# A change to a kernel

A Trainium2 kernel in raw Bass. Each change is traced through the code before it is run; then its result is given, and at the end why.

## The inputs

The reference program's inputs, by name, type and shape:

~~~text
x: float32 [10000, 512]
src: int32 [2500]
dst: int32 [2500]
edge_attr_8: float32 [2500, 8]
edge_weight: float32 [2500]
node_vec: float32 [10000]
L0_gnn_ln_g: float32 [512]
L0_gnn_ln_b: float32 [512]
L0_gnn_Wq: float32 [512, 512]
L0_gnn_bq: float32 [512]
L0_gnn_Wk: float32 [512, 512]
L0_gnn_bk: float32 [512]
L0_gnn_Wv: float32 [512, 512]
L0_gnn_bv: float32 [512]
L0_gnn_W1: float32 [512, 512]
L0_gnn_b1: float32 [512]
L0_gnn_W2: float32 [512, 512]
L0_gnn_b2: float32 [512]
L0_ffn_Wr: float32 [512, 4]
L0_ffn_br: float32 [4]
L0_ffn_Wgate: float32 [4, 512, 4]
L0_ffn_bgate: float32 [4, 4]
L0_ffn_W1: float32 [16, 512, 32]
L0_ffn_W3: float32 [16, 512, 32]
L0_ffn_W2: float32 [16, 32, 512]
L1_gnn_W0_1: float32 [512, 512]
L1_gnn_W1_1: float32 [512, 512]
L1_gnn_b1: float32 [512]
L1_gnn_W0_2: float32 [512, 512]
L1_gnn_W1_2: float32 [512, 512]
L1_gnn_b2: float32 [512]
L1_ffn_router_w: float32 [512, 8]
L1_ffn_w1: float32 [8, 512, 32]
L1_ffn_b1: float32 [8, 32]
L1_ffn_w2: float32 [8, 32, 512]
L1_ffn_b2: float32 [8, 512]
L1_ffn_gamma: float32 [8, 512]
L1_ffn_beta: float32 [8, 512]
~~~

## The kernel

This version passes the check below. Parts that the changes do not touch are left out, as marked.

~~~python
from contextlib import ExitStack
import concourse.bass as bass
from concourse import mybir
F32 = mybir.dt.float32
F32R = mybir.dt.float32r
BF16 = mybir.dt.bfloat16
I32 = mybir.dt.int32
ALU = mybir.AluOpType
ACT = mybir.ActivationFunctionType
X_AXIS = mybir.AxisListType.X
P = 128
D = 512
KC = D // P
N = 10000
NG = 20
T = 4
GR = T * P
NT = NG * T
NPAD = NG * GR
E = 2500
ET = 20
EG = ET // T
EP = ET * P
HEADS = 8
HD = D // HEADS
NO_SLOT = 1 << 20
REC_S = 12
# ... lines 28 to 42 left out
def hold(eng):
    eng.nop(nofuse=True)
class Steps:
    def __init__(self, eng, sem, base=0):
        self.eng, self.sem, self.base, self.n = eng, sem, base, 0
# ... lines 48 to 51 left out
    def settle(self):
        self.eng.wait_ge(self.sem, self.base + self.n)
# ... lines 54 to 61 left out
    def sb(self, name, shape, dt=F32):
        return self.stack.enter_context(self.nc.sbuf_tensor(f"{self.tag}_{name}", shape, dt, side=self.side))
    def ps(self, name):
        return self.stack.enter_context(self.nc.psum_tensor(f"{self.tag}_{name}", [P, D], F32))
    def sem(self, name):
        self.sems.append(self.nc.alloc_semaphore(name=f"{self.tag}_{name}"))
        return self.sems[-1]
# ... lines 69 to 72 left out
def sort_phase(nc, a, k):
    with ExitStack() as stack:
        c = Core(nc, stack, "sort")
        raw = {x: c.sb(f"raw_{x}", [P, EP], I32) for x in "sd"}
        row = {x: c.sb(f"row_{x}", [P, EP]) for x in "sd"}
        col_i = {x: c.sb(f"col_i_{x}", [P, ET], I32) for x in "sd"}
# ... lines 79 to 84 left out
        mask = {e: c.sb(f"mask_{e}", [P, 4, EP], BF16) for e in ("dve", "act")}
        ones = c.sb("ones", [P, 1], BF16)
        one = c.sb("one", [1, 1])
        rank_row = {x: c.sb(f"rank_row_{x}", [1, EP]) for x in "sd"}
        rank = {x: c.sb(f"rank_{x}", [P, ET], I32) for x in "sd"}
# ... lines 90 to 96 stand in the diff
        rec_in, rec_made = c.sem("rec_in"), c.sem("rec_made")
        dve, act = c.sem("dve"), c.sem("act")
        mask_made = {e: c.sem(f"mask_made_{e}") for e in ("dve", "act")}
        mask_used = {e: c.sem(f"mask_used_{e}") for e in ("dve", "act")}
        maker = ["act" if j % 5 in (1, 3) else "dve" for j in range(ET)]
# ... lines 102 to 107 left out
        tails_made, stored, scattered = c.sem("tails_made"), c.sem("stored"), c.sem("scattered")
        block = stack.enter_context(nc.Block())
        @block.sync
        def _(sp):
            for x in "sd":
                sp.dma_start(raw[x][:], a[f"key_{x}"].broadcast_to([P, EP])).then_inc(keys_in, 16)
# ... lines 114 to 124 stand in the diff
            pool.memset(tri[:], 0.5).then_inc(tri_made, 1)
            pool.wait_ge(tri_made, 1)
# ... lines 127 to 132 stand in the diff
                               base=0, pattern=[[-1, P]], channel_multiplier=1).then_inc(tri_made, 1)
            r = Steps(pool, rec_made)
            r(pool.memset(rec["s"][:, :, 2 + HEADS:REC_S], 0))
            r(pool.memset(rec["d"][:, :, 3:REC_D], 0))
            pool.wait_ge(keys_in, 64)
# ... lines 138 to 144 left out
            for n, (x, out) in enumerate((("s", k.rec_s), ("d", k.rec_d))):
                pool.wait_ge(rank_made, n + 1)
                for t in range(ET):
                    pool.indirect_dma_start(out[:, :], bass.IndirectOffsetOnAxis(ap=rank[x][:, t:t + 1], axis=0),
                                            rec[x][:, t, :], None, bounds_check=EP - 1,
                                            oob_is_err=False).then_inc(scattered, 16)
            pool.wait_ge(scattered, 2 * ET * 16)
        def mask_pieces(j):
            return (0, j * P), (j * P + P, EP), (j * P, j * P + P)
        @block.vector
        def _(v):
# ... lines 156 to 168 left out
            for x in "sd":
                s(v.tensor_tensor(diag[x][:], row[x][:].rearrange("p (t n) -> p t n", n=P),
                                  tri[:].unsqueeze(1).broadcast_to([P, ET, P]), ALU.add))
            s.settle()
            assert s.n == 14
            def masks(x):
                for j in range(ET):
# ... lines 176 to 180 left out
                    before, after, own = mask_pieces(j)
# ... lines 182 to 186 left out
                    if after[0] < EP:
                        v.tensor_scalar(m[:, after[0]:after[1]], row[x][:, after[0]:after[1]], key, 2.0,
                                        ALU.is_ge, ALU.mult)
                    v.tensor_scalar(m[:, own[0]:own[1]], diag[x][:, j, :], key, 2.0,
                                    ALU.is_gt, ALU.mult).then_inc(mask_made["dve"], 1)
            def ranks(n, x):
                v.wait_ge(mask_used[maker[-1]], made_before(x, ET, maker[-1]))
                for m in range(EP // D):
# ... lines 195 to 206 left out
        def _(act_):
            act_.wait_ge(dve, 14)
            for x in "sd":
                for j in range(ET):
# ... lines 211 to 214 left out
                    before, after, own = mask_pieces(j)
                    if n >= 4:
                        act_.wait_ge(mask_used["act"], n - 3)
                    if before[1]:
                        act_.activation(m[:, before[0]:before[1]], row[x][:, before[0]:before[1]],
                                        ACT.Sign, bias=lower[x][:, j:j + 1])
                    if after[0] < EP:
                        act_.activation(m[:, after[0]:after[1]], row[x][:, after[0]:after[1]],
                                        ACT.Sign, bias=upper[x][:, j:j + 1])
                    act_.activation(m[:, own[0]:own[1]], diag[x][:, j, :], ACT.Sign,
                                    bias=middle[x][:, j:j + 1]).then_inc(mask_made["act"], 1)
        @block.tensor
        def _(pe):
            pe.wait_ge(dve, 2)
            for n, x in enumerate("sd"):
                if n:
                    pe.wait_ge(row_made, 5)
                for j in range(ET):
# ... lines 233 to 235 left out
                    for m in range(EP // D):
# ... lines 237 to 246 left out
def edge_columns(v, s, key, next_key, places, flag, slot_at):
# ... lines 248 to 251 left out
    s.link(v.tensor_scalar(places[:, 2 * ET:3 * ET], places[:, 2 * ET:3 * ET], NT, None, ALU.mult))
# ... lines 253 to 255 left out
def attention_phase(nc, a, k):
    with ExitStack() as stack:
# ... lines 258 to 262 left out
        bias_in = c.sb("bias_in", [P, 3, KC])
        bias = c.sb("bias", [P, 3, KC])
# ... lines 265 to 276 left out
        with ExitStack() as inner:
            ci = Core(nc, inner, "prep")
            stage = [ci.sb(f"stage{n}", [P, KC, D]) for n in range(2)]
            next_key = {x: ci.sb(f"next_key_{x}", [P, ET], I32) for x in "sd"}
            places = ci.sb("places", [P, 3 * ET], I32)
            slot_at = {x: ci.sb(f"slot_at_{x}", [P, ET], I32) for x in "sd"}
            own_place = ci.sb("own_place", [P, ET], I32)
# ... lines 284 to 301 left out
            def _(sp):
                for x, t, w in (("s", k.rec_s, REC_S), ("d", k.rec_d, REC_D)):
                    sp.dma_start(rec[x][:], t[0:EP, :].rearrange("(t p) w -> p t w", p=P)).then_inc(recs_in, 16)
                    kk = 0 if x == "s" else 1
                    with nc.allow_non_contiguous_dma(reason="one word of each record"):
                        sp.dma_start(next_key[x][:], t[1:EP + 1, kk:kk + 1].rearrange("(t p) w -> p (t w)", p=P))\
# ... lines 308 to 310 left out
                for n, s in enumerate(("bq", "bk", "bv")):
                    sp.dma_start(bias_in[:, n, :], a[s]).then_inc(small_in, 16)
# ... lines 313 to 319 left out
                for x in "sd":
                    sp.dma_start(k.slot[x][:], k.slots[x].rearrange("(p n) o -> p (n o)", p=P)).then_inc(slots_in, 16)
                sp.wait_ge(slots_in, 32)
            @block.gpsimd
            def _(pool):
                s = Steps(pool, made)
                s(pool.iota(own_place[:], pattern=[[P, ET]], base=0, channel_multiplier=1))
# ... lines 327 to 334 left out
                s.link(pool.affine_select(out=headsel[:], in_=headsel[:], compare_op=ALU.is_ge, fill=0.0, base=0,
                                          pattern=[[P, KC], [-HD, HEADS]], channel_multiplier=1))
                s.link(pool.affine_select(out=headsel[:], in_=headsel[:], compare_op=ALU.is_ge, fill=0.0, base=HD - 1,
                                          pattern=[[-P, KC], [HD, HEADS]], channel_multiplier=-1))
                s.link(pool.affine_select(out=headsel2[:], in_=headsel2[:], compare_op=ALU.is_ge, fill=0.0, base=0,
                                          pattern=[[1, D]], channel_multiplier=-HD))
                s.link(pool.affine_select(out=headsel2[:], in_=headsel2[:], compare_op=ALU.is_ge, fill=0.0,
                                          base=HD - 1, pattern=[[-1, D]], channel_multiplier=HD))
                for n, x in enumerate("sd"):
                    pool.wait_ge(chain, 8 * (n + 1))
                    for t in range(ET):
                        pool.indirect_dma_start(k.slots[x][:, :],
                                                bass.IndirectOffsetOnAxis(ap=slot_at[x][:, t:t + 1], axis=0),
                                                own_place[:, t:t + 1], None, bounds_check=NPAD - 1,
                                                oob_is_err=False).then_inc(slots_out, 16)
            @block.vector
            def _(v):
# ... lines 352 to 356 left out
                for kc in range(KC):
                    s(v.tensor_copy(b1_wide[:, kc, :], b1_col[:, kc:kc + 1].broadcast_to([P, P])))
# ... lines 359 to 363 left out
                for i in range(2 * EG):
                    if i >= 2:
                        v.wait_ge(diagonal_summed, i - 1)
                    v.tensor_tensor(flag_diag[:, i % 2], k.ident[:].unsqueeze(1).broadcast_to([P, T, P]),
                                    flag["sd"[i // EG]][:, (i % EG) * T:(i % EG) * T + T].unsqueeze(2)
                                    .broadcast_to([P, T, P]), ALU.mult).then_inc(diagonal_made, 1)
# ... lines 370 to 439 left out
def project_edges(nc, a, k, stack, hi, lo, bias, headsel, scores, value):
# ... lines 441 to 458 left out
    at_made = c.sem("at_made")
# ... lines 460 to 471 left out
    def gather(pool, g, x):
# ... lines 473 to 475 left out
        pool.tensor_copy(at[x][:], k.rec["s"][:, ds(4 * g, T), n]).then_inc(at_made, 1)
        pool.wait_ge(at_made, 3 * g + n + 1)
        hold(pool)
        for t in range(T):
            pool.indirect_dma_start(rows[x][:, t, :], None, a["x"][:, :],
                                    bass.IndirectOffsetOnAxis(ap=at[x][:, t:t + 1], axis=0),
                                    bounds_check=NPAD - 1, oob_is_err=False).then_inc(rows_in[x][t], 16)
# ... lines 483 to 487 left out
    def _(pool):
        def body(g):
# ... lines 490 to 494 left out
            pool.tensor_copy(attr[:], k.rec["s"][:, ds(4 * g, T), 2:10].bitcast(F32)).then_inc(at_made, 1)
# ... lines 496 to 584 left out
    def _(act_):
# ... lines 586 to 591 left out
        def body(g, last):
# ... lines 593 to 605 left out
            for cc in range(KC):
# ... lines 607 to 609 left out
                act_.activation(value[:, cc, ds(g * GR + 1, GR)], pp[cc % 2][:], ACT.Identity,
                                bias=bias[:, 2, cc:cc + 1]).then_inc(v_out, 1)
# ... lines 612 to 628 left out
    def _(pe):
# ... lines 630 to 637 left out
        def body(g, last_group):
# ... lines 639 to 648 left out
            pe.wait_ge(at_made, 3 * g + 3)
# ... lines 650 to 681 left out
def aggregate_values(nc, a, k, stack, hi, lo, headsel2, scores, value):
# ... lines 683 to 689 left out
    po = [c.ps(f"po{n}") for n in range(2)]
    chain, exp_done, att_ready = c.sem("chain"), c.sem("exp_done"), c.sem("att_ready")
    spread, weighted, summed, hi_made, lo_made = (c.sem(n) for n in ("spread", "weighted", "summed", "hi_made", "lo_made"))
    row_done, row_out = c.sem("row_done"), c.sem("row_out")
    stored = [c.sem(f"stored{n}") for n in range(2)]
# ... lines 695 to 697 left out
    def _(v):
# ... lines 699 to 710 left out
        def scan(g, cc):
# ... lines 712 to 715 left out
            v.tensor_tensor_scan(cols, same[:, ds(g * GR, GR)], cols, value[:, cc, ds(g * GR, 1)],
                                 ALU.mult, ALU.add).then_inc(summed, 1)
# ... lines 718 to 721 left out
        def body(g, last):
            for t in range(T):
# ... lines 724 to 726 left out
                v.wait_ge(stored[t % 2], 32 * g + 16 * (t // 2) + 16)
                v.tensor_tensor(out[:, t % 2, :], po[t % 2][:], k.b12[:], ALU.add).then_inc(row_out, 1)
# ... lines 729 to 739 left out
    def _(act_):
        act_.wait_ge(chain, 4)
        act_.activation(expo[:], scores[:], ACT.Exp).then_inc(exp_done, 1)
        with act_.Fori(0, EG) as g:
            for cc in range(KC):
                act_.wait_ge(summed, 4 * g + cc + 1)
                if cc == 0:
                    act_.wait_ge(row_out, 4 * g + 2)
                act_.activation(ah[:, cc, :], value[:, cc, ds(g * GR + 1, GR)], ACT.Copy).then_inc(hi_made, 1)
    @block.tensor
    def _(pe):
# ... lines 751 to 757 left out
        def body(g, last):
            if not last:
                spread_weights(g + 1)
            for t in range(T):
                pe.wait_ge(row_out, 4 * g + t + 1)
# ... lines 763 to 774 left out
    def _(sp):
        for n in range(2):
            sp.sem_inc(stored[n], 16)
        sp.sem_inc(row_out, 2)
        with sp.Fori(0, EG) as g:
            for t in range(T):
                sp.wait_ge(row_out, 4 * g + t + 3)
                sp.dma_start(k.values[ds(g * GR + t * P, P), :], out[:, t % 2, :]).then_inc(stored[t % 2], 16)
        for n in range(2):
            sp.wait_ge(stored[n], 16 + 16 * ET // 2)
def chunks(source):
    return source.rearrange("(c p) n -> p c n", p=P)
def dense0_phase(nc, a, k):
    with ExitStack() as stack:
# ... lines 789 to 808 left out
        before = c.sb("before", [P, 4, 4])
# ... lines 810 to 812 left out
        NS = T * SETS
# ... lines 814 to 819 left out
        pa, pc, po = ([c.ps(f"{n}{i}") for i in range(2)] for n in ("pa", "pc", "po"))
# ... lines 821 to 825 left out
        consts, routed_in = c.sem("consts"), c.sem("routed_in")
# ... lines 827 to 832 left out
        at_made, val_made = c.sem("at_made"), c.sem("val_made")
# ... lines 834 to 856 left out
        def _(sp):
            sp.sem_inc(y_out[0], 16)
            sp.sem_inc(y_out[1], 16)
            sp.dma_start(rbias[:], a["e_br"].broadcast_to([P, SETS * 4])).then_inc(routed_in, 16)
# ... lines 861 to 886 left out
            for n in range(2):
                sp.wait_ge(y_out[n], 16 + 16 * NT // 2)
        @block.gpsimd
        def _(pool):
# ... lines 891 to 895 left out
            s(pool.affine_select(out=before[:], in_=before[:], compare_op=ALU.is_gt, fill=0.0, base=0,
                                 pattern=[[1, 4], [-1, 4]], channel_multiplier=0))
            for m, off in ((expert, 0), (expert2, EXPERTS0 * HID1)):
                s.link(pool.affine_select(out=m[:], in_=m[:], compare_op=ALU.is_ge, fill=0.0, base=off,
                                          pattern=[[1, D]], channel_multiplier=-HID1))
                s.link(pool.affine_select(out=m[:], in_=m[:], compare_op=ALU.is_ge, fill=0.0,
                                          base=HID1 - 1 - off, pattern=[[-1, D]], channel_multiplier=HID1))
# ... lines 903 to 905 left out
            def gather(g, t):
                if t == 0:
                    pool.wait_ge(x1_made, 4 * g + 4)
                    hold(pool)
                    pool.tensor_copy(at[:], k.slot["s"][:, ds(T * g, T)]).then_inc(at_made, 1)
                pool.tensor_tensor(val[:, t, :], k.b12[:], k.zeros[:], ALU.add).then_inc(val_made, 1)
                pool.wait_ge(val_made, 4 * g + t + 1)
                pool.wait_ge(at_made, g + 1)
                hold(pool)
                pool.indirect_dma_start(val[:, t, :], None, k.values[:, :],
                                        bass.IndirectOffsetOnAxis(ap=at[:, t:t + 1], axis=0),
                                        bounds_check=EP - 1, oob_is_err=False).then_inc(val_in[t], 16)
# ... lines 918 to 984 left out
        def _(v):
            v.sem_inc(hidden, 2)
            v.sem_inc(x2_made, 2)
            v.wait_ge(consts, 8)
            v.tensor_tensor(expert_r[:], expert[:], expert2[:], ALU.add).then_inc(consts, 1)
            for part in wr:
                v.memset(part[:, :, SETS * 4:P].bitcast(F32), 0.0).then_inc(consts, 1)
            v.memset(parts[:, :, 2 * EXPERTS0:P].bitcast(F32), 0.0).then_inc(consts, 1)
# ... lines 993 to 1032 left out
            def back(g, u, t):
                v.wait_ge(down_done, 4 * g + t + 1 + 4)
                v.tensor_tensor(x[u][:, t, :], x[u][:, t, :], po[t % 2][:], ALU.add).then_inc(x2_made, 1)
# ... lines 1036 to 1047 left out
            def routing(g, between):
# ... lines 1049 to 1065 left out
                own = prob[:].unsqueeze(3).broadcast_to([P, NS, 4, 4])
# ... lines 1067 to 1145 left out
        def _(act_):
# ... lines 1147 to 1149 left out
            def norm0(g, u, t):
                if t == 0:
                    act_.wait_ge(shift_made[0], 2 * g + 2)
                act_.activation(x[u][:, t, :], x[u][:, t, :], ACT.Identity, bias=shift[0][:, t:t + 1],
                                scale=gain[:, t:t + 1]).then_inc(x0_normed, 1)
            def norm1(g, u):
                act_.wait_ge(shift_made[1], g + 1)
                for t in range(T):
                    act_.wait_ge(turned, 4 * g + t + 1)
                    act_.activation(xf[:, t, :], x[u][:, t, :], ACT.Identity, bias=shift[1][:, t:t + 1],
# ... lines 1160 to 1182 left out
            def finish(g, u, t):
# ... lines 1184 to 1186 left out
                act_.activation(y[:, t % 2, :], x[u][:, t, :], ACT.Identity, bias=shift[2][:, t:t + 1],
# ... lines 1188 to 1245 left out
        def _(pe):
# ... lines 1247 to 1249 left out
            pe.wait_ge(consts, 12)
# ... lines 1251 to 1271 left out
            def up(g, n, cc, name, out, done):
# ... lines 1273 to 1278 left out
                last.then_inc(done, 1)
# ... lines 1280 to 1287 left out
            def down(g, t, ccs):
                sl = slice(t * P, t * P + P)
                for cc in ccs:
# ... lines 1291 to 1293 left out
                    last = split3(pe, po[t % 2][:], (hh[:, cc, sl], hl[:, cc, sl]),
# ... lines 1295 to 1332 left out
            for t in range(T):
                turn(0, t, True)
            pe.wait_ge(weight_low[3], 1)
            logits(0, 0)
            turn_logits(0)
# ... lines 1338 to 1344 stand in the diff
        stage = [c.sb(f"stage{n}", [P, KC, D]) for n in range(len(jobs))]
        loaded = [c.sem(f"loaded{n}") for n in range(len(jobs))]
        weight_high, weight_low = c.sem("weight_high"), c.sem("weight_low")
        at = c.sb("at", [P, T], I32)
        weights = c.sb("weights", [P, T])
        rows = c.sb("rows", [P, T, D])
# ... lines 1351 to 1356 stand in the diff
        rows_in = [c.sem(f"rows_in{t}") for t in range(T)]
# ... lines 1358 to 1363 stand in the diff
        def _(pool):
            with pool.Fori(0, EG) as g:
                pool.wait_ge(scaled, 4 * g + 4)
                hold(pool)
                pool.tensor_copy(at[:], k.rec["d"][:, ds(T * g, T), 0]).then_inc(at_made, 1)
                pool.tensor_copy(weights[:], k.rec["d"][:, ds(T * g, T), 2].bitcast(F32)).then_inc(at_made, 1)
                pool.wait_ge(at_made, 2 * g + 2)
                for t in range(T):
                    pool.wait_ge(turned, 4 * g + t + 1)
                    hold(pool)
                    pool.indirect_dma_start(rows[:, t, :], None, source[:, :],
                                            bass.IndirectOffsetOnAxis(ap=at[:, t:t + 1], axis=0),
                                            bounds_check=NPAD - 1, oob_is_err=False).then_inc(rows_in[t], 16)
# ... lines 1377 to 1382 stand in the diff
        @block.scalar
        def _(act_):
            act_.sem_inc(row_out, 2)
            act_.sem_inc(scaled, 4)
            def scale(g, t):
                act_.wait_ge(rows_in[t], 16 * g + 16)
                act_.wait_ge(at_made, 2 * g + 2)
                act_.activation(rows[:, t, :], rows[:, t, :], ACT.Copy, scale=weights[:, t:t + 1]).then_inc(scaled, 1)
            def high(g, t):
                act_.wait_ge(summed, 4 * g + t + 1 + 4)
                act_.wait_ge(done, 4 * g + t + 1)
# ... lines 1394 to 1406 left out
            def split_high(n):
                act_.wait_ge(loaded[n], 16)
                act_.activation(jobs[n][1][:], stage[n][:], ACT.Copy).then_inc(weight_high, 1)
# ... lines 1410 to 1417 left out
            for n in range(1, len(jobs)):
# ... lines 1419 to 1421 left out
        def _(v):
            v.sem_inc(lo_made, 4)
            v.memset(sums[:], 0.0).then_inc(summed, 4)
            if beside:
                beside.zeros(v)
            def split_low(n):
# ... lines 1428 to 1434 stand in the diff
                    v.wait_ge(summed, 4 * g + t + 4)
                    v.wait_ge(lo_made, 4 * g + t + 1)
                    hold(v)
                    for kc in range(KC):
                        own = slice(kc * P, kc * P + P)
                        last = v.tensor_tensor_scan(sums[:, t, own], same[:, ds(g * GR + t * P, P)], ptr[t % 2][:, own],
                                                    sums[:, (t - 1) % T, kc * P + P - 1:kc * P + P], ALU.mult, ALU.add)
                    last.then_inc(summed, 1)
# ... lines 1443 to 1448 stand in the diff
            if beside:
                beside.arithmetic(v)
        @block.tensor
        def _(pe):
            pe.sem_inc(turned, 4)
            pe.sem_inc(done, 2)
            def turn(g, t):
                pe.wait_ge(scaled, 4 * g + t + 1 + 4)
                pe.wait_ge(summed, 4 * g + t - 1 + 4)
                for kc in range(KC):
                    own = slice(kc * P, kc * P + P)
                    last = pe.transpose(ptr[t % 2][:, own], rows[:, t, own], k.ident[:])
                last.then_inc(turned, 1)
            def product(g, t):
                pe.wait_ge(lo_made, 4 * g + t + 1 + 4)
                pe.wait_ge(row_out, 4 * g + t + 1)
                for kc in range(KC):
                    own = slice(kc * P, kc * P + P)
                    last = split3(pe, po[t % 2][:], (sh[:, t % 2, own], sl[:, t % 2, own]),
                                  (weight[0][:, kc, :], weight[1][:, kc, :]), kc == 0, kc == KC - 1)
                last.then_inc(done, 1)
# ... lines 1470 to 1481 left out
            body(EG - 1, True)
            if beside:
                beside.products(pe)
        @block.sync
# ... lines 1486 to 1493 stand in the diff
                for t in range(T):
                    sp.wait_ge(row_out, 4 * g + t + 3)
# ... lines 1496 to 1512 stand in the diff
        pty, pth, p1, p2 = ([c.ps(f"{n}{i}") for i in range(2)] for n in ("pty", "pth", "p1", "p2"))
# ... lines 1514 to 1521 stand in the diff
            c.sem(n) for n in ("h_turned", "hh_made", "hl_made", "two_done", "own_made"))
        block = stack.enter_context(nc.Block())
        @block.sync
        def _(sp):
            for t in range(T):
                sp.sem_inc(h_out[t], 16)
# ... lines 1528 to 1535 stand in the diff
            def store_h(g, t):
                sp.wait_ge(h_made, 4 * g + t + 1)
                sp.dma_start(k.h[ds(g * GR + t * P, P), :], h[:, t, :]).then_inc(h_out[t], 16)
            def store_own(g, t):
                sp.wait_ge(own_made, 4 * g + t + 1 + 2)
                sp.dma_start(k.own[ds(g * GR + t * P, P), :], own[:, t % 2, :]).then_inc(own_out[t % 2], 16)
# ... lines 1542 to 1556 left out
            for n in range(2):
                sp.wait_ge(own_out[n], 16 + 32 * NG)
        @block.gpsimd
        def _(pool):
            with pool.Fori(0, NG) as g:
# ... lines 1562 to 1575 stand in the diff
            return (g, t - 1) if t else (g - 1, T - 1)
        def low(v, g, t, bank, hi, lo, made, ready):
            v.wait_ge(ready, 4 * g + t + 1)
            v.tensor_tensor(lo[:, t % 2, :], bank[t % 2][:], hi[:, t % 2, :].bitcast(F32), ALU.subtract)\
             .then_inc(made, 1)
        @block.vector
# ... lines 1582 to 1592 stand in the diff
                    low(v, *nxt(g, t), pty, yh, yl, yl_made, yh_made)
                if behind >= 1:
                    low(v, *prv(g, t), pth, hh, hl, hl_made, hh_made)
                if behind >= 2:
                    own_term(*prv(*prv(g, t)))
                v.wait_ge(one_done, 4 * g + t + 1)
# ... lines 1599 to 1610 stand in the diff
                    if t == 1:
                        v.wait_ge(own_made, 4 * g + 2)
                        hold(v)
                        v.tensor_copy(dg2[:], diag[:, ds(T * g, T)]).then_inc(dg_made, 1)
                        v.wait_ge(dg_made, 2 * g + 2)
# ... lines 1616 to 1623 left out
            v.wait_ge(own_made, NT + 2)
        @block.scalar
        def _(act_):
# ... lines 1627 to 1629 left out
            def step(g, t, first=False, last=False):
# ... lines 1631 to 1636 left out
                act_.wait_ge(summed, 4 * g + t + 1 + 4)
# ... lines 1638 to 1649 left out
        def _(pe):
            pe.sem_inc(y_turned, 4)
            def turn(bank, src, t, done):
# ... lines 1653 to 1655 left out
                last.then_inc(done, 1)
            def product(bank, hi, lo, name, t, done):
# ... lines 1658 to 1661 left out
                last.then_inc(done, 1)
# ... lines 1663 to 1667 left out
            def product_y(g, t, wait=True):
                pe.wait_ge(yl_made, 4 * g + t + 1)
                if wait:
                    pe.wait_ge(summed, 4 * g + t - 1 + 4)
                product(p1, yh, yl, "w01", t, one_done)
# ... lines 1673 to 1677 left out
            def product_h(g, t, wait=True):
# ... lines 1679 to 1681 left out
                product(p2, hh, hl, "w02", t, two_done)
# ... lines 1683 to 1705 left out
def expert_weights(nc, a, k, c, ci, x):
# ... lines 1707 to 1731 left out
    arrived, chain, consts, turned, gram_done, square_done, zeroed = (
        ci.sem(n) for n in ("arrived", "chain", "consts", "turned", "gram_done", "square_done", "zeroed"))
# ... lines 1734 to 1736 left out
    def loads(sp):
        sp.dma_start(w1[:], chunks(a["f_w1"])).then_inc(arrived, 16)
        sp.dma_start(w2[:], chunks(a["f_w2"])).then_inc(arrived, 16)
# ... lines 1740 to 1742 left out
        for e in range(EXPERTS1):
            at = slice((e % per) * HID1, (e % per + 1) * HID1)
            for t, n in ((b2r, "f_b2"), (gr, "f_gamma")):
                sp.dma_start(t[at, e // per, :], a[n][e:e + 1, :].broadcast_to([HID1, D])).then_inc(arrived, 16)
# ... lines 1747 to 1753 left out
    def constants(pool):
        s = Steps(pool, consts)
# ... lines 1756 to 1758 left out
        def band(m, base, pattern, mult, width):
            s.link(pool.affine_select(out=m, in_=m, compare_op=ALU.is_ge, fill=0.0, base=base,
                                      pattern=pattern, channel_multiplier=mult))
            s.link(pool.affine_select(out=m, in_=m, compare_op=ALU.is_ge, fill=0.0, base=width - 1 - base,
                                      pattern=[[-q, n] for q, n in pattern], channel_multiplier=-mult))
# ... lines 1764 to 1769 left out
        s(pool.affine_select(out=x.earlier[:], in_=x.earlier[:], compare_op=ALU.is_gt, fill=0.0, base=0,
                             pattern=[[1, EXPERTS1], [-1, EXPERTS1]], channel_multiplier=0))
# ... lines 1772 to 1774 left out
    def arithmetic(v):
        s = Steps(v, chain)
        v.wait_ge(consts, 20)
# ... lines 1778 to 1858 left out
def message2_phase(nc, a, k, keep):
    with ExitStack() as stack:
# ... lines 1861 to 1863 left out
        beside = expert_weights(nc, a, k, Core(nc, keep, "ex", side="right"), c, ex)
        messages(nc, k, "msg2", k.h, [(chunks(a["g_w12"]), *w12)], k.message2, beside)
    return ex
def dense1_phase(nc, a, k, ex, out):
    with ExitStack() as stack:
# ... lines 1869 to 1871 left out
        own, msg = (c.sb(n, [P, T, D]) for n in ("own", "msg"))
# ... lines 1873 to 1898 left out
        consts = c.sem("consts")
        y_in = [[c.sem(f"y_in{u}{t}") for t in range(T)] for u in range(XS)]
        own_in, msg_in, out_done = ([c.sem(f"{n}{t}") for t in range(T)] for n in ("own_in", "msg_in", "out_done"))
        at_made, msg_made, added, relu_done, halved_low, halved_high, affine = (
            c.sem(n) for n in ("at_made", "msg_made", "added", "relu_done", "halved_low", "halved_high",
# ... lines 1904 to 1925 left out
        def _(sp):
            def load_y(g, u, t):
                sp.dma_start(x3[u][:, t, :], k.y[ds(g * GR + t * P, P), :]).then_inc(y_in[u][t], 16)
            def load_own(g, t):
                sp.wait_ge(added, 4 * g + t + 1)
                sp.dma_start(own[:, t, :], k.own[ds(g * GR + t * P, P), :]).then_inc(own_in[t], 16)
# ... lines 1932 to 1959 left out
        def _(pool):
            def gather(g):
# ... lines 1962 to 1964 left out
                pool.tensor_copy(at[:], k.slot["d"][:, ds(T * g, T)]).then_inc(at_made, 1)
                pool.memset(msg[:], 0.0).then_inc(msg_made, 1)
                pool.wait_ge(msg_made, g + 1)
                pool.wait_ge(at_made, g + 1)
                hold(pool)
                for t in range(T):
                    pool.indirect_dma_start(msg[:, t, :], None, k.message2[:, :],
                                            bass.IndirectOffsetOnAxis(ap=at[:, t:t + 1], axis=0),
                                            bounds_check=EP - 1, oob_is_err=False).then_inc(msg_in[t], 16)
            def add(g, t):
                pool.wait_ge(own_in[t], 16 * g + 16)
                pool.wait_ge(msg_in[t], 16 * g + 16)
                pool.tensor_tensor(msg[:, t, :], msg[:, t, :], own[:, t, :], ALU.add).then_inc(added, 1)
            def sum_(g, u, t):
                pool.wait_ge(relu_done, 4 * g + t + 1)
                pool.wait_ge(affine, 4 * g + t + 1)
                pool.tensor_tensor(x3[u][:, t, :], x3[u][:, t, :], msg[:, t, :], ALU.add).then_inc(halved_low, 1)
# ... lines 1982 to 2020 left out
            pool.sem_inc(added, 4)
# ... lines 2022 to 2032 left out
        def _(act_):
            def halves(i, c_, t):
                g, u = i * XS + c_, c_ % XS
                act_.wait_ge(added, 4 * g + t + 1 + 4)
                act_.activation(msg[:, t, :], msg[:, t, :], ACT.Relu, scale=0.5).then_inc(relu_done, 1)
# ... lines 2038 to 2051 left out
            def hidden(g, n, fc):
                act_.wait_ge(up_done, FC1 * g + fc + 1)
                act_.activation(hid[n][:, fc, :], pu[fc][:], ACT.Relu, bias=ex.b1[:, fc:fc + 1]).then_inc(hid_made, 1)
# ... lines 2055 to 2106 left out
        def _(v):
            v.sem_inc(halved_high, 2)
            v.sem_inc(mul_done, 16)
            v.memset(parts[:, :, 48:P].bitcast(F32), 0.0).then_inc(consts, 1)
            for n in range(2):
                v.memset(place[:, n, :], float(n)).then_inc(consts, 1)
            v.wait_ge(consts, 3)
# ... lines 2114 to 2120 left out
            def sum_(g, u, t):
                v.wait_ge(relu_done, 4 * g + t + 1)
                v.wait_ge(affine, 4 * g + t + 1)
                v.tensor_tensor(x3[u][:, t, :], x3[u][:, t, :], msg[:, t, :], ALU.add).then_inc(halved_high, 1)
# ... lines 2125 to 2159 left out
            def routing(g, n, between):
# ... lines 2161 to 2173 left out
                mine = choice.unsqueeze(3).broadcast_to([P, T, EXPERTS1, EXPERTS1])
                s(v.tensor_tensor(wins[:], other, mine, ALU.is_gt))
                link(v.tensor_tensor(ties[:], other, mine, ALU.is_equal))
                link(v.tensor_tensor(ties[:], ties[:],
                                     ex.earlier[:].unsqueeze(1).broadcast_to([P, T, EXPERTS1, EXPERTS1]), ALU.mult))
                link(v.tensor_tensor(wins[:], wins[:], ties[:], ALU.add))
                link(v.tensor_reduce(rank[:], wins[:], X_AXIS, ALU.add))
                s(v.tensor_tensor(chosen[n][:], rank[:].unsqueeze(2).broadcast_to(S4),
                                  place[:].unsqueeze(1).broadcast_to(S4), ALU.is_equal))
# ... lines 2183 to 2188 left out
            def variance(g, n, u):
# ... lines 2190 to 2193 left out
                s.link(v.tensor_tensor(var[:], var[:], ex.square[:].unsqueeze(1).broadcast_to(S3), ALU.add))
# ... lines 2195 to 2197 left out
                s.link(v.tensor_tensor(spare[:], chosen[n][:], var[:].unsqueeze(2).broadcast_to(S4), ALU.mult))
                s(v.tensor_reduce(var2[:], spare[:], X_AXIS, ALU.add))
                assert s.n == NVAR
            def coefficients(g, n):
# ... lines 2202 to 2204 left out
                s.link(v.tensor_tensor(spare[:], chosen[n][:], rs2[:].unsqueeze(3).broadcast_to(S4), ALU.mult))
# ... lines 2206 to 2280 left out
        def _(pe):
            pe.sem_inc(coef_turned, 1)
            pe.wait_ge(consts, 3)
# ... lines 2284 to 2394 left out
def program(nc, a, out):
    def dram(name, shape, dt=F32):
        return nc.dram_tensor(name, shape, dt).ap()
    with ExitStack() as stack:
        c = Core(nc, stack, "net")
# ... lines 2400 to 2406 stand in the diff
        k.slot = {x: c.sb(f"slot_{x}", [P, NT], I32) for x in "sd"}
        k.mean, k.dev = c.sb("mean", [P, NT]), c.sb("dev", [P, NT])
        with ExitStack() as edges:
            ce = Core(nc, edges, "edges")
            k.zeros, k.b12 = ce.sb("zeros", [P, D]), ce.sb("b12", [P, D])
            k.same = {x: ce.sb(f"same_{x}", [P, EP + 1], BF16) for x in "sd"}
            k.rec = {"s": ce.sb("rec_s", [P, ET, REC_S], I32), "d": ce.sb("rec_d", [P, ET, REC_D], I32)}
# ... lines 2414 to 2421 left out
def kernel(x, src, dst, edge_attr_8, edge_weight, node_vec, L0_gnn_ln_g, L0_gnn_ln_b, L0_gnn_Wq, L0_gnn_bq,
# ... lines 2423 to 2436 left out
    src, dst = padded(src, EP, N), padded(dst, EP, N)
    arrays = {
        "x": padded(x, NPAD, 0), "key_s": row(src), "key_d": row(dst), "col_s": column(src), "col_d": column(dst),
        "attr": column(padded(edge_attr_8, EP, 0)), "edge_w": column(padded(edge_weight, EP, 0)),
        "diag": column(padded(node_vec, NPAD, 0)),
# ... lines 2442 to 2451 left out
        "g_b1": row(L1_gnn_b1), "g_b2": row(L1_gnn_b2),
# ... lines 2453 to 2460 left out
    out = nc.dram_tensor("out", [NPAD, D], F32, kind="ExternalOutput").ap()
# ... lines 2462 to 2464 left out
~~~

## The check

Each version is built for the chip and then run in the instruction-level simulator with its race detector on. The run must end, and the outputs must be finite and agree with the reference within bounds. A version can fail by a data race, a semaphore race, a deadlock, NaN or inf, wrong values, a read of memory that it has not written, or a refusal by the build. The simulator fills memory that was never written with NaN and refuses most reads of bytes that still belong to an earlier tile.

## Change 1, to the kernel above

~~~diff
--- before.py
+++ after.py
@@ -90,7 +90,8 @@
         rec = {"s": c.sb("rec_s", [P, ET, REC_S], I32), "d": c.sb("rec_d", [P, ET, REC_D], I32)}
         attr = c.sb("attr", [P, ET, HEADS])
         edge_w = c.sb("edge_w", [P, ET])
-        no_slot = c.sb("no_slot", [P, NPAD // P], I32)
+        no_slot = c.sb("no_slot", [1, REC_S], I32)
+        empty_row = c.sb("empty_row", [P, NT], I32)
         counts = [c.ps(f"counts{n}") for n in range(EP // D)]
         rank_cols = c.ps("rank_cols")
         keys_in, tri_made = c.sem("keys_in"), c.sem("tri_made")
@@ -114,11 +115,11 @@
                 sp.dma_start(col_i[x][:], a[f"col_{x}"]).then_inc(keys_in, 16)
             sp.dma_start(attr[:], a["attr"]).then_inc(rec_in, 16)
             sp.dma_start(edge_w[:], a["edge_w"]).then_inc(rec_in, 16)
-            sp.wait_ge(tails_made, 1)
+            sp.wait_ge(tails_made, 2)
             sp.dma_start(k.rec_s[EP:EP + 1, :], no_slot[0:1, 0:REC_S]).then_inc(stored, 16)
             sp.dma_start(k.rec_d[EP:EP + 1, :], no_slot[0:1, 0:REC_D]).then_inc(stored, 16)
             for x in "sd":
-                sp.dma_start(k.slots[x].rearrange("(p n) o -> p (n o)", p=P), no_slot[:]).then_inc(stored, 16)
+                sp.dma_start(k.slots[x].rearrange("(p n) o -> p (n o)", p=P), empty_row[:]).then_inc(stored, 16)
             sp.wait_ge(stored, 16 * 4)
         @block.gpsimd
         def _(pool):
@@ -127,6 +128,7 @@
             pool.affine_select(out=tri[:], in_=tri[:], compare_op=ALU.is_gt, fill=0.0, base=0,
                                pattern=[[1, P]], channel_multiplier=-1).then_inc(tri_made, 1)
             pool.memset(no_slot[:], NO_SLOT).then_inc(tails_made, 1)
+            pool.iota(empty_row[:], pattern=[[0, NT]], base=EP, channel_multiplier=1).then_inc(tails_made, 1)
             pool.memset(k.ident[:], 0.0).then_inc(tri_made, 1)
             pool.wait_ge(tri_made, 3)
             pool.affine_select(out=k.ident[:], in_=k.ident[:], compare_op=ALU.not_equal, fill=1.0,
@@ -1338,7 +1340,7 @@
             for n in range(3):
                 pe.wait_ge(weight_low[n], 1)
             bodies(pe, body)
-def messages(nc, k, tag, source, jobs, table, beside=None):
+def messages(nc, k, tag, source, jobs, table, beside=None, bias_row=None):
     with ExitStack() as stack:
         c = Core(nc, stack, tag)
         weight = jobs[0][1:]
@@ -1351,6 +1353,7 @@
         sums = c.sb("sums", [P, T, D])
         sh, sl = (c.sb(n, [P, 2, D], F32R) for n in ("sh", "sl"))
         out = c.sb("out", [P, 2, D])
+        bias = c.sb("bias", [P, D]) if bias_row is not None else None
         ptr = [c.ps(f"ptr{n}") for n in range(2)]
         po = [c.ps(f"po{n}") for n in range(2)]
         at_made = c.sem("at_made")
@@ -1358,6 +1361,7 @@
         scaled, turned, summed, hi_made, lo_made, done, row_out = (
             c.sem(n) for n in ("scaled", "turned", "summed", "hi_made", "lo_made", "done", "row_out"))
         stored = [c.sem(f"stored{n}") for n in range(2)]
+        bias_in, empty_rows = c.sem("bias_in"), c.sem("empty_rows")
         block = stack.enter_context(nc.Block())
         same = k.same["d"]
         @block.gpsimd
@@ -1377,6 +1381,8 @@
             if beside:
                 beside.constants(pool)
         def copy_row(act_, g, t):
+            if bias_row is not None:
+                return
             act_.wait_ge(done, 4 * g + t + 1 + 2)
             act_.wait_ge(stored[t % 2], 32 * g + 16 * (t // 2) + 16)
             act_.activation(out[:, t % 2, :], po[t % 2][:], ACT.Copy).then_inc(row_out, 1)
@@ -1428,7 +1434,13 @@
                 v.wait_ge(weight_high, n + 1)
                 v.tensor_tensor(jobs[n][2][:], stage[n][:], jobs[n][1][:].bitcast(F32), ALU.subtract)\
                  .then_inc(weight_low, 1)
+            def add_bias(g, t):
+                v.wait_ge(done, 4 * g + t + 1 + 2)
+                v.wait_ge(stored[t % 2], 32 * g + 16 * (t // 2) + 16)
+                v.tensor_tensor(out[:, t % 2, :], po[t % 2][:], bias[:], ALU.add).then_inc(row_out, 1)
             split_low(0)
+            if bias_row is not None:
+                v.wait_ge(bias_in, 16)
             with v.Fori(0, EG) as g:
                 for t in range(T):
                     v.wait_ge(turned, 4 * g + t + 1 + 4)
@@ -1443,6 +1455,10 @@
                     v.wait_ge(hi_made, 4 * g + t + 1)
                     v.tensor_tensor(sl[:, t % 2, :], sums[:, t, :], sh[:, t % 2, :].bitcast(F32), ALU.subtract)\
                      .then_inc(lo_made, 1)
+                    if bias_row is not None and t:
+                        add_bias(g, t - 1)
+                if bias_row is not None:
+                    add_bias(g, T - 1)
             for n in range(1, len(jobs)):
                 split_low(n)
             v.wait_ge(weight_low, len(jobs))
@@ -1486,8 +1502,13 @@
         def _(sp):
             sp.sem_inc(stored[0], 16)
             sp.sem_inc(stored[1], 16)
+            if bias_row is not None:
+                sp.dma_start(bias[:], bias_row.broadcast_to([P, D])).then_inc(bias_in, 16)
             for n, (source_, _, _) in enumerate(jobs):
                 sp.dma_start(stage[n][:], source_).then_inc(loaded[n], 16)
+            if bias_row is not None:
+                sp.wait_ge(bias_in, 16)
+                sp.dma_start(table[EP:EP + P, :], bias[:]).then_inc(empty_rows, 16)
             if beside:
                 beside.loads(sp)
             with sp.Fori(0, EG) as g:
@@ -1496,17 +1517,20 @@
                     sp.dma_start(table[ds(g * GR + t * P, P), :], out[:, t % 2, :]).then_inc(stored[t % 2], 16)
             for n in range(2):
                 sp.wait_ge(stored[n], 16 + 16 * ET // 2)
+            if bias_row is not None:
+                sp.wait_ge(empty_rows, 16)
 def conv_phase(nc, a, k):
     with ExitStack() as stack:
         c = Core(nc, stack, "conv")
         w = {n: [c.sb(f"{n}_{h}", [P, KC, D], F32R) for h in ("hi", "lo")] for n in ("w11", "w01", "w02")}
-        messages(nc, k, "msg1", k.y, [(chunks(a[f"g_{n}"]), *w[n]) for n in ("w11", "w01", "w02")], k.message1)
+        messages(nc, k, "msg1", k.y, [(chunks(a[f"g_{n}"]), *w[n]) for n in ("w11", "w01", "w02")], k.message1,
+                 bias_row=a["g_b1"])
         yin = c.sb("yin", [P, T, D])
         msg = c.sb("msg", [P, T, D])
         at = c.sb("at", [P, T], I32)
         diag = c.sb("diag", [P, NT])
         dg, dg2 = c.sb("dg", [P, T]), c.sb("dg2", [P, T])
-        bias = [c.sb(f"bias{n}", [P, D]) for n in range(2)]
+        bias2 = c.sb("bias2", [P, D])
         yh, yl, hh, hl = (c.sb(n, [P, 2, D], F32R) for n in ("yh", "yl", "hh", "hl"))
         h = c.sb("h", [P, T, D])
         own = c.sb("own", [P, 2, D])
@@ -1514,8 +1538,7 @@
         consts = c.sem("consts")
         y_in, msg_in, h_out = ([c.sem(f"{n}{t}") for t in range(T)] for n in ("y_in", "msg_in", "h_out"))
         own_out = [c.sem(f"own_out{n}") for n in range(2)]
-        added = c.sem("added")
-        at_made, msg_made, dg_made = c.sem("at_made"), c.sem("msg_made"), c.sem("dg_made")
+        at_made, dg_made = c.sem("at_made"), c.sem("dg_made")
         y_turned, yh_made, yl_made, one_done, summed, h_made = (
             c.sem(n) for n in ("y_turned", "yh_made", "yl_made", "one_done", "summed", "h_made"))
         h_turned, hh_made, hl_made, two_done, own_made = (
@@ -1528,8 +1551,7 @@
             for n in range(2):
                 sp.sem_inc(own_out[n], 16)
             sp.dma_start(diag[:], a["diag"]).then_inc(consts, 16)
-            for n in range(2):
-                sp.dma_start(bias[n][:], a[f"g_b{n + 1}"].broadcast_to([P, D])).then_inc(consts, 16)
+            sp.dma_start(bias2[:], a["g_b2"].broadcast_to([P, D])).then_inc(consts, 16)
             def load(g, t):
                 sp.wait_ge(y_turned, 4 * g + t + 1)
                 sp.dma_start(yin[:, t, :], k.y[ds(g * GR + t * P, P), :]).then_inc(y_in[t], 16)
@@ -1562,14 +1584,12 @@
                 pool.wait_ge(summed, 4 * g + 4)
                 hold(pool)
                 pool.tensor_copy(at[:], k.slot["d"][:, ds(T * g, T)]).then_inc(at_made, 1)
-                pool.memset(msg[:], 0.0).then_inc(msg_made, 1)
-                pool.wait_ge(msg_made, g + 1)
                 pool.wait_ge(at_made, g + 1)
                 hold(pool)
                 for t in range(T):
                     pool.indirect_dma_start(msg[:, t, :], None, k.message1[:, :],
                                             bass.IndirectOffsetOnAxis(ap=at[:, t:t + 1], axis=0),
-                                            bounds_check=EP - 1, oob_is_err=False).then_inc(msg_in[t], 16)
+                                            bounds_check=EP + P - 1, oob_is_err=False).then_inc(msg_in[t], 16)
         def nxt(g, t):
             return (g, t + 1) if t < T - 1 else (g + 1, 0)
         def prv(g, t):
@@ -1582,11 +1602,11 @@
         def _(v):
             v.sem_inc(summed, 4)
             v.sem_inc(own_made, 2)
-            v.wait_ge(consts, 48)
+            v.wait_ge(consts, 32)
             def own_term(g, t):
                 v.wait_ge(two_done, 4 * g + t + 1)
                 v.wait_ge(own_out[t % 2], 32 * g + 16 * (t // 2) + 16)
-                v.scalar_tensor_tensor(own[:, t % 2, :], p2[t % 2][:], dg2[:, t:t + 1], bias[1][:], ALU.mult, ALU.add)\
+                v.scalar_tensor_tensor(own[:, t % 2, :], p2[t % 2][:], dg2[:, t:t + 1], bias2[:], ALU.mult, ALU.add)\
                  .then_inc(own_made, 1)
             def step(g, t, behind=2, last=False):
                 if not last:
@@ -1599,12 +1619,12 @@
                 v.wait_ge(msg_in[t], 16 * g + 16)
                 v.wait_ge(h_out[t], 16 * g + 16)
                 v.scalar_tensor_tensor(h[:, t, :], p1[t % 2][:], dg[:, t:t + 1], msg[:, t, :], ALU.mult, ALU.add)\
-                 .then_inc(added, 1)
-                v.wait_ge(added, 4 * g + t + 1)
-                v.tensor_tensor(h[:, t, :], h[:, t, :], bias[0][:], ALU.add).then_inc(summed, 1)
+                 .then_inc(summed, 1)
             def group(g, first=False, last=False):
                 for t in range(T):
                     if t == 0:
+                        v.wait_ge(summed, 4 * g + 4)
+                        hold(v)
                         v.tensor_copy(dg[:], diag[:, ds(T * g, T)]).then_inc(dg_made, 1)
                         v.wait_ge(dg_made, 2 * g + 1)
                     step(g, t, t if first else 2, last and t == T - 1)
@@ -2400,7 +2420,8 @@
         k = Tables()
         k.rec_s, k.rec_d = dram("rec_s", [EP + 1, REC_S], I32), dram("rec_d", [EP + 1, REC_D], I32)
         k.slots = {x: dram(f"slots_{x}", [NPAD, 1], I32) for x in "sd"}
-        k.values, k.message1, k.message2 = (dram(n, [EP, D]) for n in ("values", "message1", "message2"))
+        k.values, k.message2 = (dram(n, [EP, D]) for n in ("values", "message2"))
+        k.message1 = dram("message1", [EP + P, D])
         k.y, k.h, k.own = (dram(n, [NPAD, D]) for n in ("y", "h", "own"))
         k.ident, k.ones = c.sb("ident", [P, P]), c.sb("ones", [P, P])
         k.half_neg = c.sb("half_neg", [P, 32])
~~~

### Trace

1. The diff, hunk by hunk.
- Sort buffers: `no_slot` becomes `[1, REC_S]`; new `empty_row` `[P, NT]` I32.
- Sort SP: waits `tails_made` 2; both `k.slots` tables start from `empty_row`.
- Sort Pool: a new `iota` increments `tails_made`.
- `messages`: parameter `bias_row`, tile `bias`, semaphores `bias_in`, `empty_rows`; `copy_row` returns early with a bias.
- `messages` Vector: `add_bias` reads `po`, `bias`, writes `out`, increments `row_out`.
- `messages` SP: loads `bias`, writes `table[EP:EP + P, :]`, waits `empty_rows`.
- `conv_phase`: `bias_row=a["g_b1"]`; one `bias2`; `added` and `msg_made` go; `consts` 48 becomes 32; the memset of `msg` goes; the bound is EP + P - 1; one operation makes `h`; a wait on `summed` precedes the copy into `dg`.
- `program`: `message1` has EP + P rows.

2. Sort phase numbers. EP = 20 * 128 = 2560, NT = 80, NPAD = 10240. Does `no_slot` still cover its reads? SP reads `no_slot[0:1, 0:REC_S]`, 12 words, and `0:REC_D`. REC_D's value is left out, but the tile is 12 wide, so it would have to exceed 12 to overrun; the printed uses of `rec["d"]` are words 0, 2 and a zeroed tail from 3. The memset fills all 12 words. `empty_row` is written by `iota` with step 0, base 2560, multiplier 1, so partition p holds 2560 + p in all 80 columns. Both instructions add 1 to `tails_made`; only both together reach 2, and SP waits for 2. The slot view `(p n) o -> p (n o)` is [128, 80], which matches.

3. Who reads those slots? `dense0` gathers from `k.values` with `bounds_check=EP - 1` = 2559: indices 2560 to 2687 are skipped, as 1 << 20 was, and `val` keeps the `k.b12` row written before. `dense1` gathers from `k.message2` with the same bound and a memset `msg`. Thus neither reads past its EP-row table. The later scatter of `own_place` still overwrites slots of nodes with edges, with values below 2560.

4. Conv gather. Every index is now either below 2560 or in 2560..2687, and the bound is 2687, so all 128 partitions of each `msg[:, t, :]` are written. Does the missing memset leave NaN? No index is skipped, so no stale byte remains. `message1` has 2688 rows; rows 0..2559 come from the stores and 2560..2687 from `bias`. A gather may repeat a source row: the Trainium skill's DMA page says a source may repeat, only destinations must be unique.

5. Are rows 2560..2687 there before the gather? SP issues the bias load with `bias_in` +16, later `sp.wait_ge(bias_in, 16)`, then writes the table with `empty_rows` +16, and at the end waits `empty_rows` 16. The conv block starts after the messages block. The stores at `ds(g * GR + t * P, P)` end at row 2559, so they are disjoint. Vector and the DMA both only read `bias`, and Vector waits `bias_in` 16 before its loop.

6. `row_out` now has two incrementing engines: ScalarE's `act_.sem_inc(row_out, 2)` and Vector's `add_bias`. Can a wait be met by the wrong one? The first `add_bias` waits `done` 3. `done` starts at 2 by `pe.sem_inc(done, 2)`, so it needs product (0,0), which waits `row_out` 1. Only the ScalarE increment can give that, so it precedes every Vector increment by a chain of waits. SP's first wait is 3, that is 2 plus the first row.

7. PSUM and `out` reuse. Write i = 4g + t. Product i waits `row_out` i + 1, meaning i - 1 rows evacuated, rows 0..i-2; the bank `po[i % 2]` was last read by row i - 2. `add_bias` i waits `done` i + 3, so products 0..i are complete. `stored[t % 2]` starts at 16; for (0,2) the wait is 32, one store; for (2,3) it is 64 + 16 + 16 = 96, five stores, rows 1, 3, 5, 7, 9, exactly the earlier odd rows. The last, (4,3), waits 160, nine stores. The add has one PSUM and one SBUF input, legal for VectorE.

8. Can Vector now block the pipeline? In the loop, after scan and `sl` of i, Vector awaits product i - 1; its `lo_made` is already given, and `row_out` needs i - 2 rows, which exist as i - 1 do. At t = 3 it also awaits product i itself before scan i + 1. That product needs `lo_made` of i, just issued, and i - 1 rows; i rows are done. PE's order is left out (1470 to 1481). `turn(i + 1)` ahead of product i needs `summed` i + 4, that is i scans; `turn(i + 2)` needs i + 1 scans, also done. Its `scaled` comes from ScalarE, whose `high` waits `summed` of i and `done` i + 1, products through i - 2: met. The Pool gather of group g + 1 waits `scaled` of group g and `turned` of (g, t). With two `ptr` banks the printed waits admit a lookahead of two, and no cycle appears.

9. ScalarE lost the waits in `copy_row`. Did they protect `sh`? `high` has its own `act_.wait_ge(done, 4 * g + t + 1)`: products through i - 2 are complete before `sh[:, t % 2]` is rewritten. `out` and `po` are no longer touched by ScalarE.

10. Conv Vector: the old wait on `added` also ordered two uses on one engine. `h` is written once now, so no read follows on Vector. `dg` is rewritten at each group start while the previous operations read it; the new `v.wait_ge(summed, 4 * g + 4)` requires 4g completed steps beyond the initial 4, hence all readers. For g = 0 the initial 4 meets it; for g = 1, 8 requires steps 0..3, already issued ahead on the same queue, so it ends. `dg2` keeps its own wait on `own_made`.

11. `summed` now comes from the operation that reads `p1`, `dg`, `msg`. PE's `product_y` wait i + 3 means i - 1 steps, through i - 2, bank free. Pool's `summed` 4g + 4 means all of the previous group's `msg` reads, and through `msg_in` the previous reads of `at`, are finished. ScalarE's wait i + 5 sees the finished `h`. `consts`: diag 16 + `bias2` 16 = 32, the value waited for; the other engines' opening lines are partly left out and show no `consts` wait.

12. Values: formerly (p1 * dg + msg) + b1, with msg zero for empty nodes; now p1 * dg + (message + b1), with plain b1 for empty nodes. Only rounding changes. `message2` calls `messages` without a bias and `copy_row` keeps working. Space: `bias` adds 2 KiB while `messages` is open, beside about 110 KiB of its own and the weights, and conv itself loses 2 KiB.

13. Weighing. The riskiest new access is the unmasked conv gather into an uncleared `msg`; it is closed by `empty_row` with base=EP and `table[EP:EP + P, :]`, awaited through `empty_rows`. Next is the shared `row_out`, closed by `pe.wait_ge(row_out, 4 * g + t + 1)`. The remaining doubt is PE's unseen order. The forecast is that the version passes.

Verdict before the run: it passes the check (chance of passing: 87 in 100).

### Result

The version passed the check. It also gave the right result on a Trainium2 chip.

## Why change 1 passed

A near version failed with a data race:

~~~text
RaceCondition: Single-core race (core 0)
WRITE(conv_dg) without proper synchronization with prior op READ(conv_dg) which is DVE instruction #2281, but this WRITE is only synchronized with DVE instructions through #2277.
[cut]
~~~

From that version to this one:

~~~diff
--- before.py
+++ after.py
@@ -1624,4 +1624,6 @@
                 for t in range(T):
                     if t == 0:
+                        v.wait_ge(summed, 4 * g + 4)
+                        hold(v)
                         v.tensor_copy(dg[:], diag[:, ds(T * g, T)]).then_inc(dg_made, 1)
                         v.wait_ge(dg_made, 2 * g + 1)
~~~

The easiest place to break was `dg`, a single tile that Vector refills every group. `v.tensor_copy(dg[:], diag[:, ds(T * g, T)])` comes right after step t = 3 of the group before, whose `scalar_tensor_tensor` reads `dg[:, t:t + 1]`. In the kernel before the change each such read added 1 to `added`, and `v.wait_ge(added, 4 * g + t + 1)` followed at once, so the read had ended before any refill. The change removes `added`.

What keeps it right is `v.wait_ge(summed, 4 * g + 4)`. `summed` starts at 4 and each step adds 1, so the value means that all 4g earlier steps are complete: 8 at g = 1 needs steps 0 to 3.

The near version differs only in lacking this wait and its `hold(v)`. Its message reports the WRITE of `conv_dg` against READ #2281, with synchronisation only through #2277. The message names no source line; #2281 is likely the t = 3 `scalar_tensor_tensor`, the last reader before the copy.

The rule comes from the message: queue order on Vector alone does not order a write after an earlier read. The Vector skill page measures a read after a write on one engine, not this direction. The near version on a chip: not run.

The trace in hindsight. The forecast was right. Step 10 decided it: it saw that the wait on `added` had ordered more than one use, and closed the refill of `dg` with the new wait at 4g + 4; the near version's message confirms that this wait is needed.

One step is false. Step 12: "about 110 KiB of its own and the weights". Without `bias`, three stages of 8 KiB, `rows` 8, `sums` 8, `sh` and `sl` 8 and `out` 4 make 52 KiB; six weight tiles of 8 KiB make 48; together 100 KiB, with `at` and `weights` 32 bytes more.

Step 8 rested on PE's left-out order and step 11 on partly unseen opening lines; the pass settles both, and the space.

To carry over. When a fusion removes a semaphore wait on the same Vector queue, list every tile that the waited-for instruction read, and check that each later refill of such a tile still waits for that reader's completion.
